# A change to a kernel

A Trainium2 kernel in raw Bass. Each change is traced through the code before it is run; then its result is given, and at the end why.

## The inputs

From the reference program:

~~~python
kernel_name = 'mk_adj_resnorm_d1_adj_r2_208f80'
_drawn_inputs = setup_inputs
def setup_inputs(seed: int=0):
    np.random.seed(seed)
    _w = jnp.asarray
    def _rec_inputs():
        import jax
        import jax.numpy as jnp
        _gk = jax.random.key(seed)
        x = 0.0001732 + 1 * jax.random.normal(jax.random.fold_in(_gk, 1), (5120, 64), jnp.float32)
        _a = jax.random.bernoulli(jax.random.fold_in(_gk, 2), 0.00078125, (5120, 5120))
        _af = _a.astype(jnp.float32)
        _af = _af * jax.random.uniform(jax.random.fold_in(_gk, 3), (5120, 5120), jnp.float32, 0.05, 0.02)
        adj = _af
        return (x, adj)
    x, adj = _rec_inputs()
    def _L0_gnn_setup():
        import jax, jax.numpy as jnp
        import numpy as np
        N_USERS = 2048
        N_ITEMS = 3072
        EMB = 64
        LN_EPS = 1e-05
        key = jax.random.key(seed)
        ks = jax.random.split(key, 10)
        N = N_USERS + N_ITEMS
        ego = jax.random.normal(ks[0], (N, EMB), jnp.float32)
        adj = (jax.random.uniform(ks[1], (N, N), jnp.float32) < 0.01).astype(jnp.float32) * 0.02
        xav = float(np.sqrt(6.0 / (EMB + EMB)))
        W_u = jax.random.uniform(ks[2], (EMB, EMB), jnp.float32, -xav, xav)
        W_i = jax.random.uniform(ks[3], (EMB, EMB), jnp.float32, -xav, xav)
        diag_u = jax.random.uniform(ks[4], (N_USERS,), jnp.float32, 0.99, 1.01)
        diag_i = jax.random.uniform(ks[5], (N_ITEMS,), jnp.float32, 0.99, 1.01)
        par_u = jax.random.uniform(ks[6], (2,), jnp.float32, 0.0, 0.99)
        par_i = jax.random.uniform(ks[7], (2,), jnp.float32, 0.0, 0.99)
        ln_gamma = jnp.ones((EMB,), jnp.float32)
        ln_beta = jnp.zeros((EMB,), jnp.float32)
        return {'ego_embeddings': ego, 'adj': adj, 'W_u': W_u, 'diag_u': diag_u, 'par_u': par_u, 'W_i': W_i, 'diag_i': diag_i, 'par_i': par_i, 'ln_gamma': ln_gamma, 'ln_beta': ln_beta}
    _L0_gnn_all = _L0_gnn_setup()
    _L0_gnn_in = {k: v for k, v in _L0_gnn_all.items() if k in ('W_u', 'diag_u', 'par_u', 'W_i', 'diag_i', 'par_i', 'ln_gamma', 'ln_beta')}
    del _L0_gnn_all
    return {'x': x, 'adj': adj, 'L0_gnn_W_u': _L0_gnn_in['W_u'], 'L0_gnn_diag_u': _L0_gnn_in['diag_u'], 'L0_gnn_par_u': _L0_gnn_in['par_u'], 'L0_gnn_W_i': _L0_gnn_in['W_i'], 'L0_gnn_diag_i': _L0_gnn_in['diag_i'], 'L0_gnn_par_i': _L0_gnn_in['par_i'], 'L0_gnn_ln_gamma': _L0_gnn_in['ln_gamma'], 'L0_gnn_ln_beta': _L0_gnn_in['ln_beta']}
def setup_inputs(seed=0):
    import zlib
    import numpy as np
    out = dict(_drawn_inputs(seed))
    spreads = {'L0_gnn_ln_gamma': (1.0, 0.2), 'L0_gnn_ln_beta': (0.0, 0.1)}
    factors = {'L0_gnn_diag_u': 8.0, 'L0_gnn_W_i': 6.328, 'L0_gnn_diag_i': 8.0}
    for name, (base, spread) in spreads.items():
        noise = np.random.default_rng([zlib.crc32(name.encode()), seed]).standard_normal(out[name].shape)
        drawn = base * np.exp(spread * noise) if base else spread * noise
        out[name] = jnp.asarray(drawn.astype(out[name].dtype))
    for name, factor in factors.items():
        out[name] = (out[name] * factor).astype(out[name].dtype)
    return out
~~~

## The kernel

This version passes the check below.

~~~python
from contextlib import ExitStack
import concourse.bass as bass
from concourse import mybir
F32 = mybir.dt.float32
BF16 = mybir.dt.bfloat16
ALU = mybir.AluOpType
ACT = mybir.ActivationFunctionType
AX_X = mybir.AxisListType.X
P = 128
S = 32
R = P // S
V = 4
QUAD = P * V
BLOCK = 512
M = BLOCK // P
EPS = 1e-5
PARTS = [(a, (a + d) % R) for d in range(R) for a in range(R)]
SHARES = ((8, 8, 0), (6, 6, 4))
LOADED = 5
T_AFTER = (4, 5)
def build(nc, x, adj, W_u, diag_u, par_u, W_i, diag_i, par_i, gamma, beta, out):
    N, D = x.shape
    NU = diag_u.shape[0]
    QUADS = N // QUAD
    PAIRS = QUADS // 2
    LAST = PAIRS - 1
    VQ = 2 * LAST
    BLOCKS = N // BLOCK
    UQ = NU // QUAD
    UP = UQ // 2
    G = 2 * V
    assert N % (2 * QUAD) == 0 and N % BLOCK == 0 and NU % (2 * QUAD) == 0 and 2 * D == P
    x_rows = x.rearrange("(q p v) f -> p q v f", p=P, v=V)
    out_rows = out.rearrange("(q p v) f -> p q v f", p=P, v=V)
    adj_rows = adj.rearrange("(q p v) c -> q p v c", p=P, v=V)
    with ExitStack() as ctx:
        def sb(name, shape, dt=F32):
            return ctx.enter_context(nc.sbuf_tensor(name, shape, dt))
        def sem(name):
            return ctx.enter_context(nc.semaphore(name))
        raw = sb("raw", [P, QUADS, V, BLOCK])
        adjT = sb("adjT", [P, QUADS, R, QUAD])
        squares = sb("squares", [P, 2, R, QUAD])
        x_sb = sb("x_sb", [P, QUADS, V, D])
        e_sb = sb("e_sb", [P, QUADS, V, D])
        tT_sb = sb("tT_sb", [P, BLOCK])
        t_sb = sb("t_sb", [P, M, D])
        ident = sb("ident", [P, P])
        centre = sb("centre", [P, 2, D])
        centre_g = sb("centre_g", [P, 2, D])
        centre_sum = sb("centre_sum", [P, 2])
        x2_sum = sb("x2_sum", [P, QUADS * V])
        root_set = sb("root_set", [P, 1])
        w2 = sb("w2", [P, 2, P])
        zeros = sb("zeros", [P, 512], BF16)
        scale = sb("scale", [P, QUADS, V])
        par = sb("par", [P, 2, 2])
        par01 = sb("par01", [P, 2])
        gb = sb("gb", [P, 2, D])
        eps = sb("eps", [P, 1])
        stat = sb("stat", [P, 6, QUADS, V])
        xT = adjT[:, 2 * LAST:QUADS, :, :].rearrange("p q i n -> p (q i) n")[:, 0:PAIRS, :]
        yT = e_sb[:, :, :, :].rearrange("p (b q) v f -> p b (q v f)", q=2)
        squares2 = raw[:, 2:4, :, :].rearrange("p q v (a n) -> p (q v a) n", a=2)[:, 0:QUADS, :]\
            .rearrange("p q (v f) -> p q v f", f=D)
        hT = raw[:, 0:2, :, :].rearrange("p q v c -> p (q v) c")[:, 0:PAIRS, :]
        h_ps = ctx.enter_context(nc.psum_tensor("h_ps", [P, PAIRS, 512], F32))
        t_ps = ctx.enter_context(nc.psum_tensor("t_ps", [P, BLOCK], F32))
        tr_ps = ctx.enter_context(nc.psum_tensor("tr_ps", [P, 2, 512], F32))
        raw_loaded = [sem(f"raw_loaded{q}") for q in range(QUADS)]
        x_loaded = sem("x_loaded")
        w_loaded = sem("w_loaded")
        scale_loaded = sem("scale_loaded")
        gb_loaded = sem("gb_loaded")
        w2_zeroed = sem("w2_zeroed")
        ident_zeroed = sem("ident_zeroed")
        ident_ready = sem("ident_ready")
        centre_set = sem("centre_set")
        centre_ready = sem("centre_ready")
        weighted = sem("weighted")
        centre_g_ready = sem("centre_g_ready")
        x2_centred = sem("x2_centred")
        constants_ready = sem("constants_ready")
        xT_done = sem("xT_done")
        xT_copied = sem("xT_copied")
        yT_done = sem("yT_done")
        yT_copied = sem("yT_copied")
        y_done = sem("y_done")
        y_scaled = sem("y_scaled")
        par_ready = sem("par_ready")
        scale_ready = sem("scale_ready")
        e_ready = sem("e_ready")
        x2_ready = sem("x2_ready")
        quad_gathered = sem("quad_gathered")
        pair_spread = sem("pair_spread")
        quad_squared = sem("quad_squared")
        vector_moved = sem("vector_moved")
        scalar_moved = sem("scalar_moved")
        rest_moved = [sem(f"rest_moved{k}") for k in range(2)]
        REST = 16 * SHARES[1][2]
        tile_turned = sem("tile_turned")
        tile_stored = sem("tile_stored")
        gather_done = sem("gather_done")
        gather_copied = sem("gather_copied")
        t_turned = sem("t_turned")
        t_ready = sem("t_ready")
        hT_copied = sem("hT_copied")
        h_centred = sem("h_centred")
        h_weighted = sem("h_weighted")
        squared1 = sem("squared1")
        summed1 = sem("summed1")
        rooted1 = sem("rooted1")
        inverted1 = sem("inverted1")
        scaled1 = sem("scaled1")
        added = sem("added")
        squared2 = sem("squared2")
        summed2 = sem("summed2")
        rooted2 = sem("rooted2")
        inverted2 = sem("inverted2")
        out_ready = sem("out_ready")
        out_stored = sem("out_stored")
        block = ctx.enter_context(nc.Block())
        UNITS = [(2 * b, 2) for b in range(LAST)] + [(2 * LAST, 1), (2 * LAST + 1, 1)]
        PAIR_OF = [q // 2 for q, _ in UNITS]
        def rows(t, u):
            q, n = UNITS[u]
            return t[:, q:q + n, :, :].rearrange("p q v f -> p (q v) f")
        def in_bank(bank, u):
            q, n = UNITS[u]
            return bank[:, 256 * (q % 2):256 * (q % 2) + 256 * n].rearrange("p (g f) -> p g f", f=D)
        def row_stat(k, u):
            q, n = UNITS[u]
            return stat[:, k, q:q + n, :].rearrange("p q v -> p (q v)")
        def over_row(k, u):
            return row_stat(k, u).unsqueeze(2).to_broadcast([P, V * UNITS[u][1], D])
        def wait(eng, s, n):
            if not isinstance(n, int) or n > 0:
                eng.wait_ge(s, n)
        def couple(b, c):
            return 2 * b + c // 2, 2 * (c % 2)
        def first(j):
            return isinstance(j, int) and j == 0
        def outer(j):
            return isinstance(j, int) and j in (0, BLOCKS - 1)
        def turned_from(j):
            return VQ - 2 if outer(j) else VQ
        def tiles_before(j, q):
            return (0 if first(j) else j * G + G) + V * (q - turned_from(j))
        def squared_before(j, q):
            return q if first(j) else j * VQ - 2 + q
        def rest_before(j, q):
            return q // 2 if first(j) else j * (VQ // 2) - 1 + q // 2
        def early_quads(j):
            return range(T_AFTER[0 if outer(j) else 1] + 1)
        def later_quads(j):
            return range(T_AFTER[0 if outer(j) else 1] + 1, turned_from(j))
        def early_shares(j, q):
            return first(j) and q < LOADED
        def shares(j, q):
            v, a, d = SHARES[0 if early_shares(j, q) else 1]
            return PARTS[:v], PARTS[v:v + a], PARTS[v + a:]
        def part(q, k, i, to):
            return squares[S * i:S * i + S, k, to, :], adjT[S * to:S * to + S, q, i, :]
        @block.sync
        def _(sp):
            def load(j, q):
                if not first(j) and q < turned_from(j - 1):
                    if first(j - 1):
                        sp.wait_ge(quad_gathered, q + 1)
                    sp.wait_ge(quad_squared, squared_before(j - 1, q) + 1)
                elif not first(j):
                    sp.wait_ge(tile_turned, tiles_before(j - 1, q + 1))
                sp.dma_start(raw[:, q, :, :], adj_rows[q, :, :, bass.ds(j * BLOCK, BLOCK)])\
                    .then_inc(raw_loaded[q], 16)
            def move(j, q):
                for i, to in shares(j, q)[2]:
                    src, dst = part(q, q % 2, i, to)
                    sp.dma_start(dst, src).then_inc(rest_moved[q % 2], 16)
            sp.dma_start(x_sb[:, :, :, :], x_rows).then_inc(x_loaded, 16)
            sp.wait_ge(w2_zeroed, 1)
            for k, w in enumerate((W_u, W_i)):
                for a in range(2):
                    sp.dma_start(w2[D * a:D * a + D, k, D * a:D * a + D], w).then_inc(w_loaded, 16)
            for q in range(QUADS):
                load(0, q)
            def whole_block(j):
                for q in range(QUADS):
                    load(j + 1, q)
                    if q < turned_from(j):
                        move(j, q)
            whole_block(0)
            with sp.Fori(1, BLOCKS - 1) as j:
                whole_block(j)
            for q in range(turned_from(BLOCKS - 1)):
                sp.wait_ge(quad_squared, squared_before(BLOCKS - 1, q) + 1)
                move(BLOCKS - 1, q)
            for u, (q, n) in enumerate(UNITS):
                sp.wait_ge(out_ready, u + 1)
                sp.dma_start(out_rows[:, q:q + n, :, :], e_sb[:, q:q + n, :, :]).then_inc(out_stored, 16)
            sp.wait_ge(out_stored, 16 * len(UNITS))
        @block.gpsimd
        def _(pool):
            nc.gpsimd.memset(ident[:, :], 0.0).then_inc(ident_zeroed, 1)
            nc.gpsimd.memset(w2[:, :, :], 0.0).then_inc(w2_zeroed, 1)
            pool.wait_ge(ident_zeroed, 1)
            nc.gpsimd.affine_select(out=ident[:, :], in_=ident[:, :], compare_op=ALU.not_equal, fill=1.0,
                                    base=0, pattern=[[-1, P]], channel_multiplier=1).then_inc(ident_ready, 1)
            for b in range(PAIRS):
                pool.wait_ge(y_scaled, b + 1)
                s = e_sb[:, 2 * b:2 * b + 2, :, :]
                nc.gpsimd.tensor_tensor(s, s, x_sb[:, 2 * b:2 * b + 2, :, :], ALU.add).then_inc(e_ready, 1)
            for k, g in enumerate((gamma, beta)):
                pool.dma_start(gb[:, k, :], g.partition_broadcast(P)).then_inc(gb_loaded, 16)
            pool.wait_ge(e_ready, PAIRS)
            x2 = x_sb[:, :, :, :].rearrange("p q v f -> p (q v) f")
            nc.gpsimd.tensor_tensor(x2, x2, x2, ALU.add).then_inc(x2_ready, 1)
            pool.wait_ge(gb_loaded, 16 * 2)
            pool.wait_ge(x2_ready, 1)
            nc.gpsimd.tensor_tensor(x2, x2, gb[:, 1:2, :].to_broadcast([P, QUADS * V, D]), ALU.add)\
                .then_inc(x2_ready, 1)
            nc.gpsimd.memset(centre[:, :, :], 0.0).then_inc(centre_set, 1)
            pool.wait_ge(centre_set, 1)
            for a in range(2):
                nc.gpsimd.memset(centre[D * a:D * a + D, a, :], -1.0 / D).then_inc(centre_set, 1)
            pool.wait_ge(centre_set, 3)
            cc = centre[:, :, :].rearrange("p a f -> p (a f)")
            nc.gpsimd.tensor_tensor(cc, cc, ident[:, :], ALU.add).then_inc(centre_ready, 1)
        BEFORE_T = 1
        HELD = 3
        @block.scalar
        def _(act):
            for k, p in enumerate((par_u, par_i)):
                act.dma_start(par[:, k, :], p.partition_broadcast(P)).then_inc(scale_loaded, 16)
            for a, b, d in ((0, UQ, diag_u), (UQ, QUADS, diag_i)):
                act.dma_start(scale[:, a:b, :], d.rearrange("(q p v) -> p q v", p=P, v=V)).then_inc(scale_loaded, 16)
            for b in range(PAIRS):
                act.wait_ge(xT_done, b + 1)
                nc.scalar.copy(xT[:, b, :], h_ps[:, b, :]).then_inc(xT_copied, 1)
            for b in range(PAIRS):
                act.wait_ge(yT_done, b + 1)
                nc.scalar.copy(yT[:, b, :], h_ps[:, b, :]).then_inc(yT_copied, 1)
            def move(j, q, a=0, b=R * R):
                mine = shares(j, q)[1]
                for n in range(a, min(b, len(mine))):
                    if n == 0:
                        act.wait_ge(quad_squared, squared_before(j, q) + 1)
                    src, dst = part(q, q % 2, *mine[n])
                    copied = nc.scalar.copy(dst, src)
                    if n == len(mine) - 2 and early_shares(j, q):
                        copied.then_inc(rest_moved[q % 2], REST)
                    if n == len(mine) - 1:
                        copied.then_inc(scalar_moved, 1)
            def store(j, q, v):
                act.wait_ge(tile_turned, tiles_before(j, q) + v + 1)
                nc.scalar.copy(adjT[:, q, :, v * P:v * P + P].rearrange("p i (m r) -> p m i r", m=M),
                               tr_ps[:, v % 2, :].rearrange("p (m i r) -> p m i r", m=M, i=R)).then_inc(tile_stored, 1)
            def early(j):
                for q in early_quads(j)[:-1]:
                    move(j, q)
                move(j, early_quads(j)[-1], 0, HELD)
            def over(j):
                for q in range(turned_from(j), VQ):
                    for v in range(V):
                        store(j, q, v)
                store(j, VQ, 0)
                store(j, VQ, 1)
                move(j, early_quads(j)[-1], HELD)
                store(j, VQ, 2)
                store(j, VQ, 3)
                for v in range(V):
                    move(j, later_quads(j)[0], 2 * v, 2 * v + 2)
                    store(j, VQ + 1, v)
                move(j, later_quads(j)[0], 2 * V)
                for q in later_quads(j)[1:]:
                    move(j, q)
            early(0)
            over(0)
            early(1)
            with act.Fori(2, BLOCKS - 1) as j:
                over(j - 1)
                early(j)
            over(BLOCKS - 2)
            early(BLOCKS - 1)
            over(BLOCKS - 1)
            act.wait_ge(constants_ready, 2)
            nc.scalar.activation(root_set[:, :], eps[:, :], ACT.Sqrt)
            def copy_hT(b):
                act.wait_ge(pair_spread, PAIRS * (BLOCKS - 1) + b + 1)
                nc.scalar.copy(hT[:, b, :], h_ps[:, b, :]).then_inc(hT_copied, 1)
            def square1(u):
                act.wait_ge(h_centred, PAIR_OF[u] + 1)
                nc.scalar.activation(rows(e_sb, u), in_bank(h_ps[:, PAIR_OF[u], :], u), ACT.Square)\
                    .then_inc(squared1, 1)
            def square2(u):
                act.wait_ge(added, u + 1)
                nc.scalar.activation(rows(squares2, u), rows(e_sb, u), ACT.Square).then_inc(squared2, 1)
            def root(u, of, to):
                return nc.scalar.activation(row_stat(to, u), row_stat(of, u), ACT.Sqrt,
                                            bias=eps[:, :], scale=1.0 / D)
            def root1(u):
                act.wait_ge(summed1, u + 1)
                root(u, 0, 1).then_inc(rooted1, 1)
            def root2(u):
                act.wait_ge(summed2, u + 1)
                root(u, 3, 4).then_inc(rooted2, 1)
            for b in range(PAIRS):
                copy_hT(b)
                if b > 0:
                    square2(b - 1)
                    root2(b - 1)
                if b < LAST:
                    square1(b)
                    root1(b)
            for step in (square1, root1, square2, root2):
                for u in (LAST, LAST + 1):
                    step(u)
        @block.vector
        def _(dve):
            nc.vector.memset(zeros[:, :], 0.0).then_inc(constants_ready, 1)
            nc.vector.memset(eps[:, :], EPS).then_inc(constants_ready, 1)
            def square(j, q):
                k = q % 2
                dve.wait_ge(raw_loaded[q], 16 * (j + 1))
                if k == 0 and not first(j):
                    dve.wait_ge(pair_spread, (j - 1) * PAIRS + q // 2 + 1)
                n = squared_before(j, q) - 1
                wait(dve, vector_moved, n)
                wait(dve, scalar_moved, n)
                wait(dve, rest_moved[k], REST * rest_before(j, q))
                nc.vector.transpose(squares[:, k, :, :].rearrange("p t (a r) -> p a t r", r=S),
                                    raw[:, q, :, :].rearrange("p v (m t c) -> p (v m) t c", t=R, c=S))\
                    .then_inc(quad_squared, 1)
            def move(j, q, a=0, b=R * R):
                mine = shares(j, q)[0]
                for n in range(a, min(b, len(mine))):
                    if n == 0:
                        dve.wait_ge(quad_squared, squared_before(j, q) + 1)
                    src, dst = part(q, q % 2, *mine[n])
                    moved = nc.vector.tensor_copy(dst, src)
                    if n == len(mine) - 1:
                        moved.then_inc(vector_moved, 1)
            def copy_t(j):
                dve.wait_ge(gather_done, j + 1)
                nc.vector.tensor_copy(tT_sb[:, :], t_ps[:, :]).then_inc(gather_copied, 1)
            def finish_t(j):
                for half in range(2):
                    dve.wait_ge(t_turned, 2 * j + half + 1)
                    nc.vector.tensor_reduce(
                        t_sb[:, 2 * half:2 * half + 2, :],
                        tr_ps[:, half, 0:2 * P].rearrange("p (m s f) -> p m f s", m=2, s=2),
                        AX_X, ALU.add).then_inc(t_ready, 1)
            LANDED = range(1)
            for q in LANDED:
                square(0, q)
                move(0, q)
            dve.wait_ge(scale_loaded, 16 * 4)
            nc.vector.tensor_tensor(par01[:, :], par[:, :, 0], par[:, :, 1], ALU.mult).then_inc(par_ready, 1)
            dve.wait_ge(par_ready, 1)
            for k, (a, b) in enumerate(((0, UQ), (UQ, QUADS))):
                nc.vector.tensor_scalar(scale[:, a:b, :], scale[:, a:b, :], par01[:, k:k + 1], None,
                                        ALU.mult).then_inc(scale_ready, 1)
            dve.wait_ge(scale_ready, 2)
            for b in range(PAIRS):
                dve.wait_ge(y_done, b + 1)
                s = scale[:, 2 * b:2 * b + 2, :].rearrange("p q v -> p (q v)").unsqueeze(2).to_broadcast([P, G, D])
                nc.vector.tensor_tensor(e_sb[:, 2 * b:2 * b + 2, :, :].rearrange("p q v f -> p (q v) f"),
                                        h_ps[:, b, :].rearrange("p (g f) -> p g f", f=D), s,
                                        ALU.mult).then_inc(y_scaled, 1)
            def whole_block(j):
                for q in early_quads(j)[:-1]:
                    if not (first(j) and q in LANDED):
                        square(j, q)
                        move(j, q)
                q = early_quads(j)[-1]
                square(j, q)
                held = R * R if outer(j) else BEFORE_T
                move(j, q, 0, held)
                copy_t(j)
                move(j, q, held)
                finish_t(j)
                for q in later_quads(j):
                    square(j, q)
                    move(j, q)
            whole_block(0)
            with dve.Fori(1, BLOCKS - 1) as j:
                whole_block(j)
            whole_block(BLOCKS - 1)
            dve.wait_ge(gb_loaded, 16 * 2)
            dve.wait_ge(centre_ready, 1)
            nc.vector.tensor_tensor(centre_g[:, :, :], centre[:, :, :], gb[:, 0:1, :].to_broadcast([P, 2, D]),
                                    ALU.mult).then_inc(weighted, 1)
            x2 = x_sb[:, :, :, :].rearrange("p q v f -> p (q v) f")
            dve.wait_ge(x2_ready, 2)
            nc.vector.tensor_reduce(x2_sum[:, :], x2, AX_X, ALU.add).then_inc(weighted, 1)
            dve.wait_ge(weighted, 2)
            nc.vector.tensor_reduce(centre_sum[:, :], centre_g[:, :, :], AX_X, ALU.add).then_inc(weighted, 1)
            dve.wait_ge(weighted, 3)
            nc.vector.scalar_tensor_tensor(centre_g[:, :, :], centre_sum[:, :].unsqueeze(2).to_broadcast([P, 2, D]),
                                           -1.0 / D, centre_g[:, :, :], ALU.mult, ALU.add)\
                .then_inc(centre_g_ready, 1)
            nc.vector.scalar_tensor_tensor(x2, x2_sum[:, :].unsqueeze(2).to_broadcast([P, QUADS * V, D]),
                                           -1.0 / D, x2, ALU.mult, ALU.add).then_inc(x2_centred, 1)
            def first_norm(u):
                dve.wait_ge(squared1, u + 1)
                nc.vector.tensor_reduce(row_stat(0, u), rows(e_sb, u), AX_X, ALU.add).then_inc(summed1, 1)
            def add_x(u):
                dve.wait_ge(rooted1, u + 1)
                nc.vector.reciprocal(row_stat(2, u), row_stat(1, u)).then_inc(inverted1, 1)
                dve.wait_ge(inverted1, u + 1)
                dve.wait_ge(h_weighted, PAIR_OF[u] + 1)
                nc.vector.tensor_tensor(rows(e_sb, u), in_bank(tr_ps[:, PAIR_OF[u] % 2, :], u), over_row(2, u),
                                        ALU.mult).then_inc(scaled1, 1)
                dve.wait_ge(scaled1, u + 1)
                nc.vector.tensor_tensor(rows(e_sb, u), rows(e_sb, u), rows(x_sb, u), ALU.add).then_inc(added, 1)
            def second_norm(u):
                dve.wait_ge(squared2, u + 1)
                nc.vector.tensor_reduce(row_stat(3, u), rows(squares2, u), AX_X, ALU.add).then_inc(summed2, 1)
            def finish(u):
                dve.wait_ge(rooted2, u + 1)
                nc.vector.reciprocal(row_stat(5, u), row_stat(4, u)).then_inc(inverted2, 1)
                dve.wait_ge(inverted2, u + 1)
                nc.vector.tensor_tensor(rows(e_sb, u), rows(e_sb, u), over_row(5, u), ALU.mult)\
                    .then_inc(out_ready, 1)
            dve.wait_ge(x2_centred, 1)
            for b in range(PAIRS):
                if b > 0:
                    second_norm(b - 1)
                    finish(b - 1)
                if b < LAST:
                    first_norm(b)
                    add_x(b)
            for step in (first_norm, add_x, second_norm, finish):
                for u in (LAST, LAST + 1):
                    step(u)
        @block.tensor
        def _(pe):
            pe.wait_ge(ident_ready, 1)
            pe.wait_ge(x_loaded, 16)
            for b in range(PAIRS):
                for c in range(4):
                    q, v = couple(b, c)
                    last = nc.tensor.transpose(h_ps[:, b, P * c:P * c + P],
                                               x_sb[:, q, v:v + 2, :].rearrange("p v f -> p (v f)"), ident[:, :])
                last.then_inc(xT_done, 1)
            pe.wait_ge(w_loaded, 16 * 4)
            for b in range(PAIRS):
                pe.wait_ge(xT_copied, b + 1)
                nc.tensor.matmul(h_ps[:, b, :], w2[:, 0 if b < UP else 1, :], xT[:, b, :],
                                 start=True, stop=True).then_inc(yT_done, 1)
            for b in range(PAIRS):
                pe.wait_ge(yT_copied, b + 1)
                for c in range(4):
                    last = nc.tensor.transpose(h_ps[:, b, P * c:P * c + P], yT[:, b, P * c:P * c + P], ident[:, :])
                last.then_inc(y_done, 1)
            def gather(j, b, c):
                q, v = couple(b, c)
                if c % 2 == 0:
                    pe.wait_ge(raw_loaded[q], 16 * (j + 1))
                for k in range(2):
                    last = nc.tensor.matmul(t_ps[D * k:D * k + D, :], e_sb[:, q, v + k, :], raw[:, q, v + k, :],
                                            start=(b == 0 and c == 0), stop=(b == LAST and c == 3))
                if b == LAST and c == 3:
                    last.then_inc(gather_done, 1)
                elif c % 2 == 1 and b < LAST and isinstance(j, int):
                    last.then_inc(quad_gathered, 1)
            def turn_tile(j, q, v):
                if v >= 2 or q > turned_from(j):
                    pe.wait_ge(tile_stored, tiles_before(j, q) + v - 1)
                for m in range(M):
                    last = nc.tensor.transpose(tr_ps[:, v % 2, P * m:P * m + P],
                                               raw[:, q, v, P * m:P * m + P], ident[:, :])
                last.then_inc(tile_turned, 1)
            def turn_t(j, half):
                if half == 0:
                    pe.wait_ge(gather_copied, j + 1)
                pe.wait_ge(tile_stored, tiles_before(j, VQ) + half + 1)
                for m in range(2):
                    last = nc.tensor.transpose(tr_ps[:, half, P * m:P * m + P],
                                               tT_sb[:, P * (2 * half + m):P * (2 * half + m + 1)], ident[:, :])
                last.then_inc(t_turned, 1)
            def spread(j, b, m):
                if m == 0 and 2 * b < turned_from(j):
                    pe.wait_ge(vector_moved, squared_before(j, 2 * b + 2))
                    pe.wait_ge(scalar_moved, squared_before(j, 2 * b + 2))
                    for k in range(2):
                        pe.wait_ge(rest_moved[k], REST * rest_before(j, 2 * b + 2))
                elif m == 0:
                    pe.wait_ge(tile_stored, tiles_before(j, 2 * b + 2))
                for k in range(2):
                    cols = adjT[:, 2 * b + k, :, :].rearrange("p i (v m r) -> p m v i r", v=V, m=M)[:, m, :, :, :]
                    last = nc.tensor.matmul(h_ps[D * k:D * k + D, b, :], t_sb[:, m, :], cols,
                                            start=False, stop=(m == M - 1), skip_group_check=True)
                if m == M - 1:
                    last.then_inc(pair_spread, 1)
            def turn_over(j):
                def gather_next(c):
                    if not (outer(j) and not first(j)):
                        gather(j + 1, 0, c)
                for q in range(turned_from(j), VQ):
                    for v in range(V):
                        turn_tile(j, q, v)
                turn_tile(j, VQ, 0)
                turn_tile(j, VQ, 1)
                turn_t(j, 0)
                turn_t(j, 1)
                gather_next(0)
                for half in range(2):
                    pe.wait_ge(t_ready, 2 * j + half + 1)
                    turn_tile(j, VQ, 2 + half)
                gather_next(1)
                turn_tile(j, VQ + 1, 0)
                spread(j, 0, 0)
                turn_tile(j, VQ + 1, 1)
                gather_next(2)
                spread(j, 0, 1)
                turn_tile(j, VQ + 1, 2)
                gather_next(3)
                spread(j, 0, 2)
                turn_tile(j, VQ + 1, 3)
                spread(j, 0, 3)
            for b in range(PAIRS):
                pe.wait_ge(e_ready, b + 1)
                for c in range(4):
                    gather(0, b, c)
            pe.wait_ge(constants_ready, 2)
            for b in range(PAIRS):
                nc.tensor.matmul(h_ps[:, b, :], zeros[:, 0:P], zeros[:, :], start=True, stop=True)
            def whole_block(j):
                turn_over(j - 1)
                for b in range(1, PAIRS):
                    for c in range(4):
                        gather(j, b, c)
                        spread(j - 1, b, c)
            whole_block(1)
            with pe.Fori(2, BLOCKS) as j:
                whole_block(j)
            def centre_h(b):
                if b == 0:
                    pe.wait_ge(centre_g_ready, 1)
                    pe.wait_ge(tile_stored, tiles_before(BLOCKS - 1, QUADS))
                pe.wait_ge(hT_copied, b + 1)
                for to, matrix, done in ((h_ps[:, b, :], centre, h_centred), (tr_ps[:, b % 2, :], centre_g, h_weighted)):
                    if matrix is centre_g and b >= 2:
                        pe.wait_ge(scaled1, b - 1)
                    for v in range(V):
                        last = nc.tensor.matmul(to.rearrange("p (s v f) -> p v s f", s=2, v=V)[:, v, :, :],
                                                hT[:, b, P * v:P * v + P], matrix[:, :, :], start=True, stop=True)
                    last.then_inc(done, 1)
            turn_over(BLOCKS - 1)
            for b in range(1, PAIRS):
                for m in range(M):
                    spread(BLOCKS - 1, b, m)
                centre_h(b - 1)
            centre_h(LAST)
_NAMES = ["x", "adj", "L0_gnn_W_u", "L0_gnn_diag_u", "L0_gnn_par_u", "L0_gnn_W_i", "L0_gnn_diag_i",
          "L0_gnn_par_i", "L0_gnn_ln_gamma", "L0_gnn_ln_beta"]
def kernel(**inputs):
    import numpy as np
    import concourse.bacc as bacc
    from concourse.bass_utils import run_bass_kernel_spmd
    nc = bacc.Bacc("TRN2", target_bir_lowering=False, num_devices=1)
    arrays, args = {}, []
    for name in _NAMES:
        a = np.ascontiguousarray(inputs[name])
        arrays[f"in_{name}"] = a
        args.append(nc.dram_tensor(f"in_{name}", a.shape, mybir.dt.from_np(a.dtype), kind="ExternalInput").ap())
    out = nc.dram_tensor("out_0", inputs["x"].shape, F32, kind="ExternalOutput").ap()
    build(nc, *args, out)
    r = run_bass_kernel_spmd(nc, [arrays], core_ids=[0])
    return r.results[0]["out_0"]
~~~

## The check

Each version is built for the chip and then run in the instruction-level simulator with its race detector on. The run must end, and the outputs must be finite and agree with the reference within bounds. A version can fail by a data race, a semaphore race, a deadlock, NaN or inf, wrong values, a read of memory that it has not written, or a refusal by the build. The simulator fills memory that was never written with NaN and refuses most reads of bytes that still belong to an earlier tile.

## Change 1, to the kernel above

~~~diff
--- before.py
+++ after.py
@@ -15,7 +15,7 @@
 M = BLOCK // P
 EPS = 1e-5
 PARTS = [(a, (a + d) % R) for d in range(R) for a in range(R)]
-SHARES = ((8, 8, 0), (6, 6, 4))
+SHARES = ((8, 8, 0), (5, 7, 4))
 LOADED = 5
 T_AFTER = (4, 5)
 def build(nc, x, adj, W_u, diag_u, par_u, W_i, diag_i, par_i, gamma, beta, out):
@@ -24,7 +24,8 @@
     QUADS = N // QUAD
     PAIRS = QUADS // 2
     LAST = PAIRS - 1
-    VQ = 2 * LAST
+    VQ = QUADS - 1
+    EXTRA = (5, 6)
     BLOCKS = N // BLOCK
     UQ = NU // QUAD
     UP = UQ // 2
@@ -96,7 +97,7 @@
         quad_squared = sem("quad_squared")
         vector_moved = sem("vector_moved")
         scalar_moved = sem("scalar_moved")
-        rest_moved = [sem(f"rest_moved{k}") for k in range(2)]
+        rest_moved = [sem(f"rest_moved{q}") for q in range(VQ)]
         REST = 16 * SHARES[1][2]
         tile_turned = sem("tile_turned")
         tile_stored = sem("tile_stored")
@@ -142,29 +143,37 @@
             return isinstance(j, int) and j == 0
         def outer(j):
             return isinstance(j, int) and j in (0, BLOCKS - 1)
-        def turned_from(j):
-            return VQ - 2 if outer(j) else VQ
+        def squared_quads(j):
+            return [q for q in range(VQ) if not (outer(j) and q in EXTRA)]
+        def turned_quads(j):
+            return [q for q in range(QUADS) if q not in squared_quads(j)]
+        def below(quads, q):
+            return len([p for p in quads if p < q])
         def tiles_before(j, q):
-            return (0 if first(j) else j * G + G) + V * (q - turned_from(j))
+            return (0 if first(j) else V * ((QUADS - VQ) * j + len(EXTRA))) + V * below(turned_quads(j), q)
         def squared_before(j, q):
-            return q if first(j) else j * VQ - 2 + q
-        def rest_before(j, q):
-            return q // 2 if first(j) else j * (VQ // 2) - 1 + q // 2
+            return (0 if first(j) else VQ * j - len(EXTRA)) + below(squared_quads(j), q)
+        def place(j, odd, q):
+            return ((0 if first(j) else VQ * odd - len(EXTRA)) + below(squared_quads(j), q)) % 2
+        def rest_of(j, q):
+            return REST * (j + 1 - (q in EXTRA))
         def early_quads(j):
             return range(T_AFTER[0 if outer(j) else 1] + 1)
         def later_quads(j):
-            return range(T_AFTER[0 if outer(j) else 1] + 1, turned_from(j))
+            return [q for q in squared_quads(j) if q > T_AFTER[0 if outer(j) else 1]]
         def early_shares(j, q):
             return first(j) and q < LOADED
         def shares(j, q):
             v, a, d = SHARES[0 if early_shares(j, q) else 1]
             return PARTS[:v], PARTS[v:v + a], PARTS[v + a:]
+        def bank(q, v):
+            return v // 2 % 2 * (1 - v % 2) if q == VQ else v % 2
         def part(q, k, i, to):
             return squares[S * i:S * i + S, k, to, :], adjT[S * to:S * to + S, q, i, :]
         @block.sync
         def _(sp):
             def load(j, q):
-                if not first(j) and q < turned_from(j - 1):
+                if not first(j) and q in squared_quads(j - 1):
                     if first(j - 1):
                         sp.wait_ge(quad_gathered, q + 1)
                     sp.wait_ge(quad_squared, squared_before(j - 1, q) + 1)
@@ -172,10 +181,10 @@
                     sp.wait_ge(tile_turned, tiles_before(j - 1, q + 1))
                 sp.dma_start(raw[:, q, :, :], adj_rows[q, :, :, bass.ds(j * BLOCK, BLOCK)])\
                     .then_inc(raw_loaded[q], 16)
-            def move(j, q):
+            def move(j, odd, q):
                 for i, to in shares(j, q)[2]:
-                    src, dst = part(q, q % 2, i, to)
-                    sp.dma_start(dst, src).then_inc(rest_moved[q % 2], 16)
+                    src, dst = part(q, place(j, odd, q), i, to)
+                    sp.dma_start(dst, src).then_inc(rest_moved[q], 16)
             sp.dma_start(x_sb[:, :, :, :], x_rows).then_inc(x_loaded, 16)
             sp.wait_ge(w2_zeroed, 1)
             for k, w in enumerate((W_u, W_i)):
@@ -183,17 +192,18 @@
                     sp.dma_start(w2[D * a:D * a + D, k, D * a:D * a + D], w).then_inc(w_loaded, 16)
             for q in range(QUADS):
                 load(0, q)
-            def whole_block(j):
+            def whole_block(j, odd):
                 for q in range(QUADS):
                     load(j + 1, q)
-                    if q < turned_from(j):
-                        move(j, q)
-            whole_block(0)
-            with sp.Fori(1, BLOCKS - 1) as j:
-                whole_block(j)
-            for q in range(turned_from(BLOCKS - 1)):
+                    if q in squared_quads(j):
+                        move(j, odd, q)
+            whole_block(0, 0)
+            with sp.Fori(1, BLOCKS - 2, 2) as j:
+                whole_block(j, 1)
+                whole_block(j + 1, 0)
+            for q in squared_quads(BLOCKS - 1):
                 sp.wait_ge(quad_squared, squared_before(BLOCKS - 1, q) + 1)
-                move(BLOCKS - 1, q)
+                move(BLOCKS - 1, (BLOCKS - 1) % 2, q)
             for u, (q, n) in enumerate(UNITS):
                 sp.wait_ge(out_ready, u + 1)
                 sp.dma_start(out_rows[:, q:q + n, :, :], e_sb[:, q:q + n, :, :]).then_inc(out_stored, 16)
@@ -239,49 +249,42 @@
             for b in range(PAIRS):
                 act.wait_ge(yT_done, b + 1)
                 nc.scalar.copy(yT[:, b, :], h_ps[:, b, :]).then_inc(yT_copied, 1)
-            def move(j, q, a=0, b=R * R):
+            def move(j, odd, q, a=0, b=R * R):
                 mine = shares(j, q)[1]
                 for n in range(a, min(b, len(mine))):
                     if n == 0:
                         act.wait_ge(quad_squared, squared_before(j, q) + 1)
-                    src, dst = part(q, q % 2, *mine[n])
+                    src, dst = part(q, place(j, odd, q), *mine[n])
                     copied = nc.scalar.copy(dst, src)
                     if n == len(mine) - 2 and early_shares(j, q):
-                        copied.then_inc(rest_moved[q % 2], REST)
+                        copied.then_inc(rest_moved[q], REST)
                     if n == len(mine) - 1:
                         copied.then_inc(scalar_moved, 1)
             def store(j, q, v):
                 act.wait_ge(tile_turned, tiles_before(j, q) + v + 1)
                 nc.scalar.copy(adjT[:, q, :, v * P:v * P + P].rearrange("p i (m r) -> p m i r", m=M),
-                               tr_ps[:, v % 2, :].rearrange("p (m i r) -> p m i r", m=M, i=R)).then_inc(tile_stored, 1)
-            def early(j):
+                               tr_ps[:, bank(q, v), :].rearrange("p (m i r) -> p m i r", m=M, i=R)).then_inc(tile_stored, 1)
+            def whole_block(j, odd):
                 for q in early_quads(j)[:-1]:
-                    move(j, q)
-                move(j, early_quads(j)[-1], 0, HELD)
-            def over(j):
-                for q in range(turned_from(j), VQ):
+                    move(j, odd, q)
+                q = early_quads(j)[-1]
+                move(j, odd, q, 0, HELD)
+                for turned in turned_quads(j)[:-1]:
                     for v in range(V):
-                        store(j, q, v)
+                        store(j, turned, v)
                 store(j, VQ, 0)
+                move(j, odd, q, HELD, HELD + 2)
                 store(j, VQ, 1)
-                move(j, early_quads(j)[-1], HELD)
                 store(j, VQ, 2)
+                move(j, odd, q, HELD + 2)
                 store(j, VQ, 3)
-                for v in range(V):
-                    move(j, later_quads(j)[0], 2 * v, 2 * v + 2)
-                    store(j, VQ + 1, v)
-                move(j, later_quads(j)[0], 2 * V)
-                for q in later_quads(j)[1:]:
-                    move(j, q)
-            early(0)
-            over(0)
-            early(1)
-            with act.Fori(2, BLOCKS - 1) as j:
-                over(j - 1)
-                early(j)
-            over(BLOCKS - 2)
-            early(BLOCKS - 1)
-            over(BLOCKS - 1)
+                for q in later_quads(j):
+                    move(j, odd, q)
+            whole_block(0, 0)
+            with act.Fori(1, BLOCKS - 2, 2) as j:
+                whole_block(j, 1)
+                whole_block(j + 1, 0)
+            whole_block(BLOCKS - 1, (BLOCKS - 1) % 2)
             act.wait_ge(constants_ready, 2)
             nc.scalar.activation(root_set[:, :], eps[:, :], ACT.Sqrt)
             def copy_hT(b):
@@ -318,24 +321,29 @@
         def _(dve):
             nc.vector.memset(zeros[:, :], 0.0).then_inc(constants_ready, 1)
             nc.vector.memset(eps[:, :], EPS).then_inc(constants_ready, 1)
-            def square(j, q):
-                k = q % 2
+            def square(j, odd, q):
+                k = place(j, odd, q)
                 dve.wait_ge(raw_loaded[q], 16 * (j + 1))
-                if k == 0 and not first(j):
+                if not first(j) and (q % 2 == 0 or q - 1 not in squared_quads(j)):
                     dve.wait_ge(pair_spread, (j - 1) * PAIRS + q // 2 + 1)
                 n = squared_before(j, q) - 1
                 wait(dve, vector_moved, n)
                 wait(dve, scalar_moved, n)
-                wait(dve, rest_moved[k], REST * rest_before(j, q))
+                if q >= 2:
+                    before = squared_quads(j)[below(squared_quads(j), q) - 2]
+                    dve.wait_ge(rest_moved[before], rest_of(j, before))
+                elif not first(j):
+                    before = VQ + q - 2
+                    dve.wait_ge(rest_moved[before], rest_of(j - 1, before))
                 nc.vector.transpose(squares[:, k, :, :].rearrange("p t (a r) -> p a t r", r=S),
                                     raw[:, q, :, :].rearrange("p v (m t c) -> p (v m) t c", t=R, c=S))\
                     .then_inc(quad_squared, 1)
-            def move(j, q, a=0, b=R * R):
+            def move(j, odd, q, a=0, b=R * R):
                 mine = shares(j, q)[0]
                 for n in range(a, min(b, len(mine))):
                     if n == 0:
                         dve.wait_ge(quad_squared, squared_before(j, q) + 1)
-                    src, dst = part(q, q % 2, *mine[n])
+                    src, dst = part(q, place(j, odd, q), *mine[n])
                     moved = nc.vector.tensor_copy(dst, src)
                     if n == len(mine) - 1:
                         moved.then_inc(vector_moved, 1)
@@ -343,16 +351,13 @@
                 dve.wait_ge(gather_done, j + 1)
                 nc.vector.tensor_copy(tT_sb[:, :], t_ps[:, :]).then_inc(gather_copied, 1)
             def finish_t(j):
-                for half in range(2):
-                    dve.wait_ge(t_turned, 2 * j + half + 1)
-                    nc.vector.tensor_reduce(
-                        t_sb[:, 2 * half:2 * half + 2, :],
-                        tr_ps[:, half, 0:2 * P].rearrange("p (m s f) -> p m f s", m=2, s=2),
-                        AX_X, ALU.add).then_inc(t_ready, 1)
+                dve.wait_ge(t_turned, j + 1)
+                nc.vector.tensor_reduce(t_sb[:, :, :], tr_ps[:, 1, :].rearrange("p (m s f) -> p m f s", m=M, s=2),
+                                        AX_X, ALU.add).then_inc(t_ready, 1)
             LANDED = range(1)
             for q in LANDED:
-                square(0, q)
-                move(0, q)
+                square(0, 0, q)
+                move(0, 0, q)
             dve.wait_ge(scale_loaded, 16 * 4)
             nc.vector.tensor_tensor(par01[:, :], par[:, :, 0], par[:, :, 1], ALU.mult).then_inc(par_ready, 1)
             dve.wait_ge(par_ready, 1)
@@ -366,25 +371,26 @@
                 nc.vector.tensor_tensor(e_sb[:, 2 * b:2 * b + 2, :, :].rearrange("p q v f -> p (q v) f"),
                                         h_ps[:, b, :].rearrange("p (g f) -> p g f", f=D), s,
                                         ALU.mult).then_inc(y_scaled, 1)
-            def whole_block(j):
+            def whole_block(j, odd):
                 for q in early_quads(j)[:-1]:
                     if not (first(j) and q in LANDED):
-                        square(j, q)
-                        move(j, q)
+                        square(j, odd, q)
+                        move(j, odd, q)
                 q = early_quads(j)[-1]
-                square(j, q)
+                square(j, odd, q)
                 held = R * R if outer(j) else BEFORE_T
-                move(j, q, 0, held)
+                move(j, odd, q, 0, held)
                 copy_t(j)
-                move(j, q, held)
+                move(j, odd, q, held)
                 finish_t(j)
                 for q in later_quads(j):
-                    square(j, q)
-                    move(j, q)
-            whole_block(0)
-            with dve.Fori(1, BLOCKS - 1) as j:
-                whole_block(j)
-            whole_block(BLOCKS - 1)
+                    square(j, odd, q)
+                    move(j, odd, q)
+            whole_block(0, 0)
+            with dve.Fori(1, BLOCKS - 2, 2) as j:
+                whole_block(j, 1)
+                whole_block(j + 1, 0)
+            whole_block(BLOCKS - 1, (BLOCKS - 1) % 2)
             dve.wait_ge(gb_loaded, 16 * 2)
             dve.wait_ge(centre_ready, 1)
             nc.vector.tensor_tensor(centre_g[:, :, :], centre[:, :, :], gb[:, 0:1, :].to_broadcast([P, 2, D]),
@@ -464,28 +470,31 @@
                 elif c % 2 == 1 and b < LAST and isinstance(j, int):
                     last.then_inc(quad_gathered, 1)
             def turn_tile(j, q, v):
-                if v >= 2 or q > turned_from(j):
+                if q == VQ and v == 2:
+                    pe.wait_ge(t_ready, j + 1)
+                elif q == VQ and v > 0:
+                    pe.wait_ge(tile_stored, tiles_before(j, q) + (v + 1) // 2)
+                elif v >= 2 or q > turned_quads(j)[0]:
                     pe.wait_ge(tile_stored, tiles_before(j, q) + v - 1)
                 for m in range(M):
-                    last = nc.tensor.transpose(tr_ps[:, v % 2, P * m:P * m + P],
+                    last = nc.tensor.transpose(tr_ps[:, bank(q, v), P * m:P * m + P],
                                                raw[:, q, v, P * m:P * m + P], ident[:, :])
                 last.then_inc(tile_turned, 1)
-            def turn_t(j, half):
-                if half == 0:
-                    pe.wait_ge(gather_copied, j + 1)
-                pe.wait_ge(tile_stored, tiles_before(j, VQ) + half + 1)
-                for m in range(2):
-                    last = nc.tensor.transpose(tr_ps[:, half, P * m:P * m + P],
-                                               tT_sb[:, P * (2 * half + m):P * (2 * half + m + 1)], ident[:, :])
+            def turn_t(j):
+                pe.wait_ge(gather_copied, j + 1)
+                if turned_quads(j)[0] < VQ:
+                    pe.wait_ge(tile_stored, tiles_before(j, VQ))
+                for m in range(M):
+                    last = nc.tensor.transpose(tr_ps[:, 1, P * m:P * m + P], tT_sb[:, P * m:P * m + P], ident[:, :])
                 last.then_inc(t_turned, 1)
             def spread(j, b, m):
-                if m == 0 and 2 * b < turned_from(j):
-                    pe.wait_ge(vector_moved, squared_before(j, 2 * b + 2))
-                    pe.wait_ge(scalar_moved, squared_before(j, 2 * b + 2))
-                    for k in range(2):
-                        pe.wait_ge(rest_moved[k], REST * rest_before(j, 2 * b + 2))
-                elif m == 0:
-                    pe.wait_ge(tile_stored, tiles_before(j, 2 * b + 2))
+                for q in (2 * b, 2 * b + 1) if m == 0 else ():
+                    if q in squared_quads(j):
+                        pe.wait_ge(vector_moved, squared_before(j, q + 1))
+                        pe.wait_ge(scalar_moved, squared_before(j, q + 1))
+                        pe.wait_ge(rest_moved[q], rest_of(j, q))
+                    else:
+                        pe.wait_ge(tile_stored, tiles_before(j, q + 1))
                 for k in range(2):
                     cols = adjT[:, 2 * b + k, :, :].rearrange("p i (v m r) -> p m v i r", v=V, m=M)[:, m, :, :, :]
                     last = nc.tensor.matmul(h_ps[D * k:D * k + D, b, :], t_sb[:, m, :], cols,
@@ -496,27 +505,21 @@
                 def gather_next(c):
                     if not (outer(j) and not first(j)):
                         gather(j + 1, 0, c)
-                for q in range(turned_from(j), VQ):
+                for q in turned_quads(j)[:-1]:
                     for v in range(V):
                         turn_tile(j, q, v)
                 turn_tile(j, VQ, 0)
+                turn_t(j)
+                gather_next(0)
                 turn_tile(j, VQ, 1)
-                turn_t(j, 0)
-                turn_t(j, 1)
-                gather_next(0)
-                for half in range(2):
-                    pe.wait_ge(t_ready, 2 * j + half + 1)
-                    turn_tile(j, VQ, 2 + half)
+                turn_tile(j, VQ, 2)
                 gather_next(1)
-                turn_tile(j, VQ + 1, 0)
+                turn_tile(j, VQ, 3)
                 spread(j, 0, 0)
-                turn_tile(j, VQ + 1, 1)
                 gather_next(2)
                 spread(j, 0, 1)
-                turn_tile(j, VQ + 1, 2)
                 gather_next(3)
                 spread(j, 0, 2)
-                turn_tile(j, VQ + 1, 3)
                 spread(j, 0, 3)
             for b in range(PAIRS):
                 pe.wait_ge(e_ready, b + 1)
~~~

### Trace

1. Hunks in order.
- SHARES[1] becomes (5,7,4); VQ becomes 9, with EXTRA=(5,6).
- `rest_moved`: nine semaphores, one per quad.
- Helpers: `squared_quads`, `turned_quads`, `below`, `place`, `rest_of`, `bank`; `tiles_before` and `squared_before` are rewritten.
- SP: load condition, move slot by `place`, Fori with step 2.
- ACT: one `whole_block`, stores read `bank(q, v)`.
- DVE: new slot and rest waits in `square`; `finish_t` is one reduce of `tr_ps` bank 1, with one `t_ready` per block.
- PE: new waits in `turn_tile`, `turn_t`, `spread`; order in `turn_over`.

2. Counts. With QUADS=10 and BLOCKS=10, blocks 0 and 9 square {0,1,2,3,4,7,8} and turn {5,6,9}; blocks 1..8 square 0..8 and turn 9. Squares before block j: block 1 gives 9-2=7, block 2 gives 16, block 9 gives 79; 7+8·9=79 agrees. Tiles: block 1 gives 4·3=12, block 9 gives 4·11=44, and the end is `tiles_before(9, 10)`=56. The loop `Fori(1, BLOCKS - 2, 2)` takes j=1,3,5,7 and covers blocks 1..8; block 9 follows with odd 1.

3. Slot parity. `squared_before` has the parity of j plus the position, because 9j-2 has the parity of j. `place` uses 9·odd-2: 7 for odd, -2 for even. Block 0 ends with quad 8 at index 6, slot 0; block 1 quad 0 is index 7, slot 1. Alternation is kept across the boundary, and SP, ACT and DVE all use the same function.

4. Slot reuse in `square`. The transpose may overwrite a slot once the square two earlier has been moved. `n = squared_before(j, q) - 1` gives that for `vector_moved` and `scalar_moved`, since ACT moves in quad order. For DMA shares, block 0 quad 7 is position 5, so `before` is quad 3; quad 8 gives quad 4. Block 1 quads 0 and 1 wait on quads 7 and 8 of block 0 through `VQ + q - 2`. Block 9 quad 7 gives quad 3 again. Each is the true predecessor by two.

5. Values of `rest_moved[q]`. Quads 0..4 in block 0 have no DMA share; ACT adds 64 at copy n=6 of 8, although copy n=7 is still to come; that last copy is covered by `scalar_moved`. Quads 7 and 8 get four DMAs of 16 from SP. Quads 5 and 6 start in block 1, so `rest_of` = 64·(j+1-1) = 64 at j=1. Can increments of block j+1 help meet a block j wait? Block j+1's DMAs of quad q follow `square(j+1, q)`. By then DVE has waited for block j's total at position q+2 (or at the next block's 0 and 1), and `pair_spread` for block j's pair has passed, so PE's wait has passed too. Only full totals are waited on, as the Trainium skill's DMA page requires.

6. Does `quad_gathered` ever reach the value for quad 8? `load(1, 8)` now waits for 9, yet block 0 increments only under `b < LAST`, giving 8. The condition also has `isinstance(j, int)`, and PE runs `whole_block(1)` with a plain int: `turn_over(0)` calls `gather(1, 0, c)`, and c=1 supplies the ninth. That matmul follows every block 0 gather, and the TensorE page states that matmuls complete in program order, so it also proves `raw` quad 8 was read.

7. Could that late ninth increment close a cycle? SP is held before `load(1, 8)`, hence before `move(0, 8)` and `load(1, 9)`. `gather(1, 0, 1)` needs `raw_loaded[0]`>=32, already issued, tiles 5, 6 and 9 v0..v2, and `t_ready`>=1. Tile stores come from ACT after its moves of quads 0..3 and three copies of quad 4; `t_ready` comes from DVE after quad 4 and the block 0 gathers. None needs quad 8's DMA share. `spread(0, 4, 0)` does, but stands later on PE. The load is delayed, with no cycle.

8. Reload of `raw` in later blocks. `load(j+1, q)` waits for `quad_squared`. The square itself waited for `pair_spread` (j-1)·5+q//2+1 at even q, and PE issues `gather(j, b, 3)` before `spread(j-1, b, 3)`. Odd q follows its even partner on DVE. In block 9, quad 7 has no squared partner, and `q - 1 not in squared_quads(j)` adds the wait. Quad 9 reloads after all four of its tiles are turned; quads 5 and 6 in block 0 after `tile_turned` 4 and 8.

9. `tr_ps` banks for quad 9: v=0,1,2,3 use 0,0,1,0, and `turn_t` uses bank 1.
- v=1 waits for tile 0 stored, v=3 for tile 1 stored, v=2 for `t_ready`, when the reduce has left bank 1.
- v=0 in an inner block has no wait; the last users of both banks were stored before `spread(j-1, 4, 0)`, which waits for all tiles of quad 9.
- In outer blocks v=0 waits for quad 6 through v=2, the last bank 0 user; `turn_t` waits for all of quad 6.
- At the end `centre_h` waits for 56. No two engines meet in a bank.

10. `t_sb` and `tT_sb`. `turn_t(j)` follows `spread(j-1)` on PE, so the reduce overwrites `t_sb` after its readers. `copy_t(j+1)` needs `gather_done`, later than `turn_t(j)`. The reduce reads 512 contiguous fp32 as [128,4,64,2] and writes [128,4,64]: legal on VectorE, one PSUM input. `spread(j, 0, 0)` comes after v=2's `t_ready` wait.

11. `adjT`. `xT` covers quad 8 and the first part of quad 9; quad 8 is now written by moves in block 0. `square(0, 8)` follows `copy_t(0)`, which waits for `gather_done`, behind PE's last read of `xT`; ACT and SP follow `quad_squared`. `spread` now waits per quad: pair 2 of block 0 waits for quad 4's moves and quad 5's tiles, pair 3 for quad 6's tiles and quad 7's moves. Stores into quad 9 follow `tile_turned`, later on PE than `spread(j-1, 4)`.

12. ACT order as a cycle. In an inner block ACT stops at three copies of quad 5 and resumes after store 0; store 2 needs `finish_t`. DVE needs only quads through 3 moved to square quad 5, and reaches `finish_t` from its own queue. `square(j, 7)` needs quad 5 fully moved, which ACT does after store 2. It closes.

13. Tail and resources. `hT` and `squares2` lie in `raw` quads 0..3, released by the block 9 spreads of pairs 0 and 1, whose waits cover all shares. Semaphores rise by seven to 68, below the 256 on the core, of which some are reserved. The Fori signature with a step is not printed.

14. No fault was found. The riskiest new access is the load of block 1 into `raw` quad 8, closed by the int-j increment in `gather(1, 0, 1)`; the bank reuse around `turn_t` is next, closed by `pe.wait_ge(t_ready, j + 1)`. The expected result is a pass.

Verdict before the run: it passes the check (chance of passing: 88 in 100).

### Result

The version passed the check.

## Why change 1 passed

A near version failed with a data race:

~~~text
RaceCondition: Single-core race (core 0)
WRITE(squares) without proper synchronization with prior op READ(squares) that updates rest_moved5 to 16, but this WRITE only waited on rest_moved5 >= 0. The prior op is SDMA packets on HWDGE queue of SP (qSPDynamicHW) engines 0,1,2,3,4,5,6,7,8,9,10,11,12,13,14,15 (#21 on engine 0).
Prior Instruction I-86 :  SP DMACopy out=[dt.float32@adjT_set+1976320:[[20480, 32], [1, 512]]] in=[dt.float32@squares_set+3584:[[4096, 32], [1, 512]]] queue=qSPDynamicHW mode=Copy oob_is_err=True cce_op=AluOpType.bypass single_packet=False ant_dge_precooked=False  update:S[rest_moved5]+=16
[cut]
~~~

From that version to this one (the hunks that bear on the fault; 9 others are left out):

~~~diff
--- before.py
+++ after.py
@@ -26,5 +26,5 @@
     LAST = PAIRS - 1
     VQ = QUADS - 1
-    OUTER_VQ = 7
+    EXTRA = (5, 6)
     BLOCKS = N // BLOCK
     UQ = NU // QUAD
@@ -144,18 +144,22 @@
         def outer(j):
             return isinstance(j, int) and j in (0, BLOCKS - 1)
-        def turned_from(j):
-            return OUTER_VQ if outer(j) else VQ
+        def squared_quads(j):
+            return [q for q in range(VQ) if not (outer(j) and q in EXTRA)]
+        def turned_quads(j):
+            return [q for q in range(QUADS) if q not in squared_quads(j)]
+        def below(quads, q):
+            return len([p for p in quads if p < q])
         def tiles_before(j, q):
-            return (0 if first(j) else V * ((QUADS - VQ) * j + VQ - OUTER_VQ)) + V * (q - turned_from(j))
+            return (0 if first(j) else V * ((QUADS - VQ) * j + len(EXTRA))) + V * below(turned_quads(j), q)
         def squared_before(j, q):
-            return q if first(j) else j * VQ - (VQ - OUTER_VQ) + q
+            return (0 if first(j) else VQ * j - len(EXTRA)) + below(squared_quads(j), q)
         def place(j, odd, q):
-            return q % 2 if first(j) else (VQ * odd - (VQ - OUTER_VQ) + q) % 2
+            return ((0 if first(j) else VQ * odd - len(EXTRA)) + below(squared_quads(j), q)) % 2
         def rest_of(j, q):
-            return REST * (j + 1 - (q >= OUTER_VQ))
+            return REST * (j + 1 - (q in EXTRA))
         def early_quads(j):
             return range(T_AFTER[0 if outer(j) else 1] + 1)
         def later_quads(j):
-            return range(T_AFTER[0 if outer(j) else 1] + 1, turned_from(j))
+            return [q for q in squared_quads(j) if q > T_AFTER[0 if outer(j) else 1]]
         def early_shares(j, q):
             return first(j) and q < LOADED
@@ -327,7 +331,8 @@
                 wait(dve, scalar_moved, n)
                 if q >= 2:
-                    dve.wait_ge(rest_moved[q - 2], rest_of(j, q - 2))
+                    before = squared_quads(j)[below(squared_quads(j), q) - 2]
+                    dve.wait_ge(rest_moved[before], rest_of(j, before))
                 elif not first(j):
-                    before = turned_from(j - 1 if isinstance(j, int) else j) + q - 2
+                    before = VQ + q - 2
                     dve.wait_ge(rest_moved[before], rest_of(j - 1, before))
                 nc.vector.transpose(squares[:, k, :, :].rearrange("p t (a r) -> p a t r", r=S),
~~~

The easiest place to break is the hand-over of a `squares` slot between blocks. `square(1, 0)` has index 7 and writes slot 1. The slot's last reader is the quad two squares earlier, and its DMA share must have landed.

With `EXTRA = (5, 6)`, block 0 squares 0, 1, 2, 3, 4, 7, 8, so its last two squares are quads 7 and 8, as in inner blocks. `before = VQ + q - 2` is therefore right for every predecessor. At j=1, q=0 it names quad 7, and `rest_of(0, 7)` is 64·1 = 64.

In the near version block 0 squared 0 to 6, ending with 5 and 6. Inside Fori, j is no int, so `turned_from(j - 1 if isinstance(j, int) else j)` gave 9 and `before` was 7. `rest_of(j - 1, 7)` was then 64·(1-1) = 0 on the first trip, a wait that held back nothing.

The message fits. `squares_set+3584` is slot 1, to=3; `adjT_set+1976320` is partition 96, quad 5, i=0: a DMA share of block 0's quad 5, with no wait on `rest_moved5`. The WRITE is cut, but is likely the transpose of `square(1, 0)`. The deciding rule comes from the message: a compute write must wait for the DMA that reads the bytes. The DMA page agrees that only the full increment shows completion.

On a chip. No chip run of this version is shown, and a pass in the simulator leaves that open.

The trace in hindsight. The forecast was right. Step 4 decided it: it follows block 1's quads 0 and 1 to quads 7 and 8 of block 0 through `VQ + q - 2`. Step 5 adds the totals, and `rest_of(0, 7)` recounts to 64. Step 3's slots also hold: block 0 ends at index 6 in slot 0, and block 1 starts at index 7 in slot 1.

The 68 semaphores, 56 tiles and the banks 0, 0, 1, 0 all recount.

Step 14 ranks the `raw` quad 8 load as riskiest, while the near version broke at the hand-over that step 4 closes. Step 13 left the stepped Fori signature open; the pass shows that the builder accepts it.

To carry over. When the first block handles a different set of quads from the loop's blocks, work out on the loop's first trip which quad last used each slot, and check that the semaphore named there gets a wait above zero; an `isinstance(j, int)` test cannot see that trip.
